# A change to a kernel

A Trainium2 kernel in raw Bass for eight cores. Each change is traced through the code before it is run; then its result is given, and at the end why.

## The inputs

The reference program's inputs, by name, type and shape, before any split over the cores:

~~~text
x: float32 [16, 128, 256]
cond_2048: float32 [16, 256]
L0_cond_Wq: float32 [128, 128]
L0_cond_Wk: float32 [128, 128]
L0_cond_Wv: float32 [128, 128]
L0_cond_b: float32 [1]
L0_attn_w_kv_down: float32 [256, 64]
L0_attn_w_kv_up_k: float32 [64, 256]
L0_attn_w_kv_up_v: float32 [64, 256]
L0_attn_w_q_down: float32 [256, 128]
L0_attn_w_q_up: float32 [128, 256]
L0_attn_w_k_rope: float32 [256, 16]
L0_attn_w_q_rope: float32 [256, 16]
L0_attn_w_out: float32 [256, 256]
L0_cond2_coupling: float32 [256, 256]
L0_cond2_bias: float32 [256]
L0_ffn_gate_w: float32 [256, 768]
L0_ffn_up_w: float32 [256, 768]
L0_ffn_down_w: float32 [768, 256]
L0_ffn_gate_scale: float32 [768]
L0_ffn_up_scale: float32 [768]
L0_ffn_down_scale: float32 [256]
L1_cond_W_ih: float32 [256, 768]
L1_cond_W_hh: float32 [256, 768]
L1_cond_b_ih: float32 [768]
L1_cond_b_hh: float32 [768]
L1_attn_qkv_w: float32 [768, 256]
L1_attn_qkv_norm_w: float32 [256]
L1_attn_proj_w: float32 [256, 256]
L1_attn_proj_norm_w: float32 [256]
L1_attn_norm_w: float32 [256]
L1_attn_s: float32 [16]
L1_ffn_w_gate_up: float32 [1408, 256]
L1_ffn_w_down: float32 [256, 704]
~~~

## The kernel

This version passes the check below. Parts that the changes do not touch are left out, as marked.

~~~python
import itertools
import math
from collections import defaultdict
from contextlib import ExitStack
import numpy as np
from concourse import mybir
F32, BF16 = mybir.dt.float32, mybir.dt.bfloat16
I32 = mybir.dt.int32
ALU = mybir.AluOpType
ACT = mybir.ActivationFunctionType
AX = mybir.AxisListType
P = 128
CORES = 8
ALL_B = 16
B, S, D = ALL_B // CORES, 128, 256
# ... lines 16 to 19 left out
def tiles_of(nc, ctx, loads):
    return {name: ctx.enter_context(nc.sbuf_tensor(name, shape, F32)) for name, shape, _ in loads}
def count_of(loads):
    return 16 * sum(len(sources) for _, _, sources in loads)
def load(sp, io, tiles, loads, done):
    for name, shape, sources in loads:
        for n, source in enumerate(sources):
            tile = tiles[name][:, n] if len(sources) > 1 else tiles[name][:]
            src = io[source] if len(io[source].shape) > 1 else io[source].partition_broadcast(P)
            sp.dma_start(tile, src).then_inc(done, 16)
def leading(tile, pattern, **sizes):
    return tile.bitcast(BF16)[:, 1::2].rearrange(pattern, **sizes)
def attention_stage(nc, io, x1, scan, ready, next_loaded, last, last_loaded):
    assert B == 2, "the batches of a core are the two halves of the free dimension"
    UNITS = 8
    HEADS = 4 * UNITS
# ... lines 36 to 38 left out
    MAX_AT = {3: (8, 9)} | {k: (k + 6,) for k in range(4, HEADS - 6)}
    STACKS = [(0, False, 0), (0, False, 1), (0, True, 0), (0, True, 1), (1, False, None), (1, True, None),
              (2, False, None), (2, True, None), (3, False, None), (3, True, None)]
    FRONT = {0: 0, 1: 7, 2: 3, 3: 5, 4: 0, 5: 7}
    STACK_AFTER = {3: 6, 5: 7, 7: 8, 9: 9}
    NEEDED = {0: 3, 1: 4, 2: 6, 3: 6, 4: 8, 5: 8, 6: 10, 7: 10}
    USERS = [user for k in range(HEADS) for user in
             [("head", k)] + ([("stack", STACK_AFTER[k])] if k in STACK_AFTER else [])]
# ... lines 47 to 57 left out
    with ExitStack() as ctx:
# ... lines 59 to 66 left out
        wv, stack_cols = first[:, 2 * P:3 * P], first[:, 3 * P:3 * P + 4]
# ... lines 68 to 72 left out
        ident_b, ident_f = last["ident"], last["ident_f"]
# ... lines 74 to 78 left out
        wvu = sb("a_wvu", [KVC, 256])
        wout = sb("a_wout", [P, 2, 256])
        wout_lead, wout_rest = (
            leading(wout[:].rearrange("p c n -> p (c n)"), "p (c n) -> p c n", c=2), sb("a_wout_rest", [P, 2, 256], BF16))
        p1 = sb("a_p1", [P, 4, 2, 256])
        k2, q2 = sb("a_k2", [P, 4, 2, P]), sb("a_q2", [P, 4, 2, P])
        stack_q, stack_k = (t[:].rearrange("p g a s -> p (g a s)").bitcast(BF16).rearrange(
            "p (g a t) -> p g a t", g=4, a=2) for t in (q2, k2))
        t16 = sb("a_t16", [2, 2, B * 256])
        t_hi = sb("a_t_hi", [2, B * 256], BF16)
        aux_rows = sb("a_aux_rows", [2, B, 256], BF16)
        x_in, x_m = sb("a_x_in", [P, 2, 256]), sb("a_x_m", [P, 2, 256])
        hi = sb("a_hi", [P, 2, 512], BF16)
        v1_hi = sb("a_v1_hi", [P, 4, H, DH1 + 1], BF16)
        v1_mid = sb("a_v1_mid", [P, 4, H, DH1 + 1], BF16)
        q_max = sb("a_q_max", [P, 2, 256], BF16)
        nm = sb("a_nm", [P, 2, 4, 2])
        mcol = sb("a_mcol", [P, 2, 2, 4, 32], BF16)
        p1_mid = sb("a_p1_mid", [P, 4, 2, 256], BF16)
        p1_hi = leading(p1[:].rearrange("p r a t -> p (r a t)"), "p (r a t) -> p r a t", r=4, a=2)
        rec = sb("a_rec", [P, 2, 2, 4])
        y = sb("a_y", [P, 2, 2, P])
        kvl, ql = sb("a_kvl", [KVC, 256]), sb("a_ql", [P, 256])
        rope_turned, rope = sb("a_rope_turned", [ROPE, 256]), sb("a_rope", [P, 2, 256])
        k2_mid, q2_mid = sb("a_k2_mid", [P, 4, 2, P], BF16), sb("a_q2_mid", [P, 4, 2, P], BF16)
        k2_hi, q2_hi = (leading(t[:].rearrange("p g a s -> p (g a s)"), "p (g a s) -> p g a s", g=4, a=2)
                        for t in (k2, q2))
        v2_hi, v2_mid = sb("a_v2_hi", [P, 2, H, DH2 + 1], BF16), sb("a_v2_mid", [P, 2, H, DH2 + 1], BF16)
        nm2 = sb("a_nm2", [P, 2, 4])
        mcol2 = sb("a_mcol2", [P, 2, 4, 32], BF16)
        max2 = sb("a_max2", [P, 2, P], BF16)
        p2, p2_mid = sb("a_p2", [P, 2, 4, P]), sb("a_p2_mid", [P, 2, 4, P], BF16)
        p2_hi = leading(p2[:].rearrange("p a g s -> p (a g s)"), "p (a g s) -> p a g s", a=2, g=4)
        rec2 = sb("a_rec2", [P, 2, 4])
        o2 = sb("a_o2", [P, 2, H, DH2])
        o2t, o2t_rest = sb("a_o2t", [P, 2, 2, P]), sb("a_o2t_rest", [P, 2, 2, P], BF16)
        o2t_lead = leading(o2t[:].rearrange("p c a n -> p (c a n)"), "p (c a n) -> p c a n", c=2, a=2)
        ps = ctx.enter_context(nc.psum_tensor("a_ps", [P, 8, 512], F32))
        v_bank, turned = ps[:, 6, :], ps[:, 3, 0:P].bitcast(BF16)
        sums = [ps[:, 0, :], ps[:, 7, :]]
        loaded, setup, consts_ready = sem("a_loaded"), sem("a_setup"), sem("a_consts_ready")
        row_loaded, first_loaded, others_loaded = sem("a_row_loaded"), sem("a_first_loaded"), sem("a_others_loaded")
        x_loaded, ident_loaded, early_loaded = sem("a_x_loaded"), sem("a_ident_loaded"), sem("a_early_loaded")
        r_c_loaded = sem("a_r_c_loaded")
        mask_loaded, x_m_ready, c_hi_ready = sem("a_mask_loaded"), sem("a_x_m_ready"), sem("a_c_hi_ready")
        halves_ready, magic_ready, rounded = sem("a_halves_ready"), sem("a_magic_ready"), sem("a_rounded")
        rests_ready, iota_ready = sem("a_rests_ready"), sem("a_iota_ready")
        lag_ready, neg_s_ready, decay_ready = sem("a_lag_ready"), sem("a_neg_s_ready"), sem("a_decay_ready")
        proj, hi_ready, mid_ready = sem("a_proj"), sem("a_hi_ready"), sem("a_mid_ready")
        v_proj, v_ready, v_hi_ready = sem("a_v_proj"), sem("a_v_ready"), sem("a_v_hi_ready")
        p1m_ready, p2m_ready, v2_hi_ready = sem("a_p1m_ready"), sem("a_p2m_ready"), sem("a_v2_hi_ready")
        q2_mid_ready, k2_mid_ready = sem("a_q2_mid_ready"), sem("a_k2_mid_ready")
        s1, max_done = sem("a_s1"), sem("a_max_done")
        mcol_hi, mcol_ready, mrow, qmax_ready = sem("a_mcol_hi"), sem("a_mcol_ready"), sem("a_mrow"), sem("a_qmax_ready")
        s2, p1_ready, p1_used = sem("a_s2"), sem("a_p1_ready"), sem("a_p1_used")
        y_ready, o2t_rest_ready, wout_rest_ready = sem("a_y_ready"), sem("a_o2t_rest_ready"), sem("a_wout_rest_ready")
        lat, lat_ready = sem("a_lat"), sem("a_lat_ready")
        rope_turned_ready, rope_done, rope_ready = sem("a_rope_turned_ready"), sem("a_rope_done"), sem("a_rope_ready")
        kq2, kq2_ready = sem("a_kq2"), sem("a_kq2_ready")
        v2p, v2_ready = sem("a_v2p"), sem("a_v2_ready")
        t1, red2_done, mcol2_hi, max2_done = sem("a_t1"), sem("a_red2_done"), sem("a_mcol2_hi"), sem("a_max2_done")
        mrow2, max2_ready = sem("a_mrow2"), sem("a_max2_ready")
        t2, p2_ready, o2_done, o2_ready = sem("a_t2"), sem("a_p2_ready"), sem("a_o2_done"), sem("a_o2_ready")
        o2t_done, o2t_ready, y2 = sem("a_o2t_done"), sem("a_o2t_ready"), sem("a_y2")
        chain, pool_chain, x1_loaded = sem("a_chain"), sem("a_pool_chain"), sem("a_x1_loaded")
        aux_ready, aux_k_ready, pick_ready, wout_loaded = sem("a_aux_ready"), sem("a_aux_k_ready"), sem("a_pick_ready"), sem("a_wout_loaded")
        SETUP, CONSTS_READY = 6, 1
        block = ctx.enter_context(nc.Block())
        CONSTS = [(pick_f, "pick"), (rope_w, "rope_w"), (turns, "turns"),
                  (spread, "spread"), (wkvd, "wkvd"), (wqd, "wqd"), (wku, "wku"), (wqu, "wqu"), (wvu, "wvu")]
        EARLY, COLUMNS, LATER = SCAN_LOADS[:1], SCAN_LOADS[1:2], SCAN_LOADS[2:]
        magic = magic_of(last)
        gru = [(scan["g_ih"], ready["ih_hi"], ready["ih_mid"]), (scan["c_w"], ready["hh_hi"], ready["hh_mid"])]
        w_f, w8 = scan["g_w_f"], ready["w8"]
        CHUNKS, CHUNK = 3, 2 * FF0 // 3
        QK_ORDER = [(0, False), (1, False), (0, True), (1, True), (2, False), (3, False), (2, True), (3, True)]
        QK_BANKS = (4, 5, 6, 7, 6, 7, 6, 7)
        def heads2(u):
            gp, rp, par = u // 4, u // 2 % 2, u % 2
            return gp, rp, par
# ... lines 159 to 168 stand in the diff
            sp.dma_start(others[:], io["others"]).then_inc(others_loaded, 16)
            load(sp, io, scan, EARLY, r_c_loaded)
            sp.dma_start(wout[:], io["wout"]).then_inc(wout_loaded, 16)
            for tile, name in CONSTS:
                sp.dma_start(tile[:], io[name]).then_inc(loaded, 16)
            load(sp, io, scan, LATER, next_loaded)
            sp.dma_start(x1[:], io["x_fsb"]).then_inc(x1_loaded, 16)
            load(sp, io, last, LAST_LOADS, last_loaded)
        @block.gpsimd
        def _(pool):
            pool.memset(v1_hi[:], 1.0).then_inc(setup, 1)
            pool.memset(mcol[:], 0.0).then_inc(setup, 1)
            pool.memset(v1_mid[:], 0.0).then_inc(setup, 1)
            pool.memset(v2_hi[:], 1.0).then_inc(setup, 1)
            pool.memset(v2_mid[:], 0.0).then_inc(setup, 1)
            pool.memset(mcol2[:], 0.0).then_inc(setup, 1)
            pool.memset(last["ones"][:], 1.0).then_inc(iota_ready, 1)
            pool.memset(last["minus_round"][:], -ROUND).then_inc(iota_ready, 1)
            pool.iota(lag[:], [[1, P]], base=0, channel_multiplier=-1,
                      allow_small_or_imprecise_dtypes=True).then_inc(iota_ready, 1)
            pool.wait_ge(row_loaded, 16)
            nc.gpsimd.tensor_copy(aux_k[:], aux_f).then_inc(aux_k_ready, 1)
            pool.wait_ge(iota_ready, 3)
            nc.gpsimd.tensor_scalar(causal[:], lag[:], 0.0, None, ALU.is_ge).then_inc(lag_ready, 1)
            pool.wait_ge(lag_ready, 1)
            nc.gpsimd.tensor_scalar(lag[:], lag[:], 0.0, None, ALU.max).then_inc(lag_ready, 1)
            pool.wait_ge(ident_loaded, 16)
            nc.gpsimd.tensor_copy(ident_b[:], ident_f[:]).then_inc(consts_ready, 1)
            linked = [0]
            def link(ins):
                linked[0] += 1
                ins.then_inc(pool_chain, 1)
                pool.wait_ge(pool_chain, linked[0])
            pool.wait_ge(early_loaded, count_of(COLUMNS))
            scan_constants(nc, scan, ready, link)
            def split_max(u):
                pool.wait_ge(max_done, 4 * u + 4)
                if u >= 2:
                    pool.wait_ge(mrow, u - 1)
                cols = mcol[:, u % 2, :, :, :]
                negated = nm[:, u % 2, :, :].rearrange("p j a -> p a j")
                nc.gpsimd.tensor_copy(cols[:, :, :, 26], negated).then_inc(mcol_hi, 1)
                pool.wait_ge(mcol_hi, u + 1)
                nc.gpsimd.tensor_tensor(cols[:, :, :, 27], negated, cols[:, :, :, 26],
                                        ALU.subtract).then_inc(mcol_ready, 1)
            def p1_rest(k):
                pool.wait_ge(p1_ready, k + 1)
                if k >= 4:
                    pool.wait_ge(p1_used, k - 3)
                nc.gpsimd.tensor_tensor(p1_mid[:, k % 4], p1[:, k % 4], p1_hi[:, k % 4],
                                        ALU.subtract).then_inc(p1m_ready, 1)
            def scan_weights(n):
                cols = slice(n % CHUNKS * CHUNK, (n % CHUNKS + 1) * CHUNK)
                flat = "p c n -> p (c n)"
                if n < 2 * CHUNKS:
                    w, gru_hi, gru_mid = gru[n // CHUNKS]
                    pool.wait_ge(halves_ready, n // CHUNKS + 1)
                    part = nc.gpsimd.tensor_tensor(gru_mid[:].rearrange(flat)[:, cols], w[:].rearrange(flat)[:, cols],
                                                   gru_hi[:].rearrange(flat)[:, cols], ALU.subtract)
                elif n < 3 * CHUNKS:
                    pool.wait_ge(magic_ready, 1)
                    part = nc.gpsimd.tensor_tensor(w_f[:, 0, cols], w_f[:, 0, cols], magic[:, 0, cols], ALU.add)
                else:
                    pool.wait_ge(rests_ready, n - CHUNKS + 1)
                    part = nc.gpsimd.tensor_tensor(w8[:, 0, cols], w_f[:, 0, cols], magic[:, 0, cols], ALU.subtract)
                part.then_inc(rests_ready, 1)
            pool.wait_ge(setup, SETUP)
            split_max(0)
            c_f, c_hi, c_mid = scan["r_c"], ready["c_hi"], ready["c_mid"]
            pool.wait_ge(c_hi_ready, 1)
            nc.gpsimd.tensor_tensor(c_mid[:], c_f[:], c_hi[:], ALU.subtract).then_inc(c_hi_ready, 1)
            for k in range(HEADS):
                p1_rest(k)
                if k % 4 == 0 and k // 4 + 1 < UNITS:
                    split_max(k // 4 + 1)
            pool.wait_ge(wout_loaded, 16)
            nc.gpsimd.tensor_tensor(wout_rest[:], wout[:], wout_lead, ALU.subtract).then_inc(wout_rest_ready, 1)
            for n in range(2 * CHUNKS):
                scan_weights(n)
            def k2_rest(g):
                pool.wait_ge(kq2_ready, QK_ORDER.index((g, True)) + 1)
                nc.gpsimd.tensor_tensor(k2_mid[:, g], k2[:, g], k2_hi[:, g], ALU.subtract).then_inc(k2_mid_ready, 1)
            def split_max2(u):
                gp, rp, par = heads2(u)
                pool.wait_ge(red2_done, u + 1)
                if u >= 2:
                    pool.wait_ge(mrow2, u - 1)
                cols = mcol2[:, par, 2 * rp:2 * rp + 2, 4 * gp:4 * gp + 4].rearrange("p j (g two) -> p j g two", two=2)
                negated = nm2[:, par, :].rearrange("p (j g) -> p j g", j=2)
                nc.gpsimd.tensor_copy(cols[:, :, :, 0], negated).then_inc(mcol2_hi, 1)
                pool.wait_ge(mcol2_hi, u + 1)
                nc.gpsimd.tensor_tensor(cols[:, :, :, 1], negated, cols[:, :, :, 0],
                                        ALU.subtract).then_inc(max2_done, 1)
            k2_rest(0)
            k2_rest(1)
            split_max2(0)
            beside = iter(range(2 * CHUNKS, 4 * CHUNKS))
            scan_weights(next(beside))
            split_max2(1)
            k2_rest(2)
            k2_rest(3)
            split_max2(2)
            for u in range(UNITS):
                pool.wait_ge(p2_ready, u + 1)
                if u >= 2:
                    pool.wait_ge(o2_done, u - 1)
                nc.gpsimd.tensor_tensor(p2_mid[:, u % 2], p2[:, u % 2], p2_hi[:, u % 2],
                                        ALU.subtract).then_inc(p2m_ready, 1)
                if u + 3 < UNITS:
                    split_max2(u + 3)
                if u in (2, 4, 5):
                    scan_weights(next(beside))
            for n in beside:
                scan_weights(n)
        @block.tensor
        def _(pe):
            pe.wait_ge(setup, 1)
            warm = v1_hi[:].rearrange("p m h d -> p (m h d)")
# ... lines 287 to 292 stand in the diff
                w = w_stack[is_k][0] if g == 0 else w_stack[is_k][1][:, g - 1, :]
                if is_k:
                    nc.tensor.matmul(out, w, x_m[:, batches, :], start=True, stop=False)
                    mm = nc.tensor.matmul(out, aux_k[:], aux_rows[:, batches, :], start=False, stop=True)
                else:
                    mm = nc.tensor.matmul(out, w, x_in[:, batches, :], start=True, stop=True)
                mm.then_inc(proj, 1)
            def bank_released(user):
                at = place_of[user] - 3
                if at < 0:
                    return
                kind, n = USERS[at]
                if kind == "head":
                    pe.wait_ge(p1_ready, n + 1)
                else:
                    pe.wait_ge(mid_ready, n + 1)
            def scores_for_max(k):
                u, j = k // 4, k % 4
                if k >= 2:
                    pe.wait_ge(max_done, k - 1)
                rows = slice(32 * j, 32 * j + 32)
                for qt in range(2):
                    mm = nc.tensor.matmul(ps[:, 1 + k % 2, qt * 256:(qt + 1) * 256],
                                          stack_q[rows, u // 2, u % 2, qt * P:(qt + 1) * P],
                                          stack_k[rows, u // 2, u % 2, :], start=True, stop=True)
                mm.then_inc(s1, 1)
            def max_rows(u):
                pe.wait_ge(mcol_ready, u + 1)
                if u >= 1:
                    pe.wait_ge(qmax_ready, u)
                for qt in range(2):
                    mm = nc.tensor.transpose(turned[:, qt * P:(qt + 1) * P],
                                             mcol[:, u % 2, qt, :, :], ident_b[:])
                mm.then_inc(mrow, 1)
            def scores_for_exp(k):
                u, j = k // 4, k % 4
                if j == 0:
                    pe.wait_ge(qmax_ready, u + 1)
                bank_released(("head", k))
                rows = slice(32 * j, 32 * j + 32)
                for kc in range(2):
                    mm = nc.tensor.matmul(ps[:, bank_of(("head", k)), kc * 256:(kc + 1) * 256],
                                          stack_k[rows, u // 2, u % 2, kc * P:(kc + 1) * P],
                                          q_max[rows, u % 2, :], start=True, stop=True)
                mm.then_inc(s2, 1)
            def values(k):
                u, j = k // 4, k % 4
                g, par = u // 2, u % 2
                if j == 0 and u >= 2:
                    pe.wait_ge(y_ready, u - 1)
                pe.wait_ge(p1m_ready, k + 1)
                terms = ((p1_hi, v1_hi), (p1_hi, v1_mid), (p1_mid, v1_hi))
                for qt in range(2):
                    at = (qt * 4 + j) * (DH1 + 1)
                    for kc in range(2):
                        for n, (pr, v) in enumerate(terms):
                            mm = nc.tensor.matmul(sums[u % 2][:, at:at + DH1 + 1],
                                                  pr[:, k % 4, kc, qt * P:(qt + 1) * P],
# ... lines 351 to 382 stand in the diff
            scores_for_exp(1)
# ... lines 384 to 389 stand in the diff
            scores_for_max(7)
            for k in range(3, HEADS):
                if k % 4 == 3 and k // 4 + 1 < UNITS:
                    max_rows(k // 4 + 1)
                scores_for_exp(k)
                for n in MAX_AT.get(k, ()):
                    if n % 4 == 0:
                        pe.wait_ge(mid_ready, NEEDED[n // 4])
                    scores_for_max(n)
                if k in STACK_AFTER:
                    bank_released(("stack", STACK_AFTER[k]))
                    stack(STACK_AFTER[k])
# ... lines 402 to 407 stand in the diff
                                          start=kc == 0, stop=kc == 1)
                return mm
            pe.wait_ge(loaded, 16 * len(CONSTS))
            pe.wait_ge(max_done, HEADS)
            pe.wait_ge(qmax_ready, UNITS)
            pe.wait_ge(y_ready, UNITS - 1)
            over_time(1, ROPE, rope_w, 0)
            for k in range(HEADS - LAG, HEADS):
                values(k)
            over_time(2, KVC, wkvd, 0)
            pe.wait_ge(y_ready, UNITS)
            over_time(1, ROPE, rope_w, 1).then_inc(lat, 1)
            over_time(2, KVC, wkvd, 1).then_inc(lat, 1)
            over_time(3, P, wqd, 0)
            over_time(3, P, wqd, 1).then_inc(lat, 1)
            pe.wait_ge(rope_turned_ready, 1)
            for is_k in range(2):
                mm = nc.tensor.matmul(ps[:, 0, is_k * 256:(is_k + 1) * 256], spread[:, is_k, :], rope_turned[:],
                                      start=True, stop=True)
            mm.then_inc(rope_done, 1)
            def queries_keys(n):
                g, is_k = QK_ORDER[n]
                if n >= 4:
                    pe.wait_ge(kq2_ready, n - 1)
                if is_k:
                    mm = nc.tensor.matmul(ps[:, QK_BANKS[n], 0:256], wku[:, g, :], kvl[:], start=True, stop=True)
                else:
                    mm = nc.tensor.matmul(ps[:, QK_BANKS[n], 0:256], wqu[:, g, :], ql[:], start=True, stop=True)
                mm.then_inc(kq2, 1)
            def scores2_for_max(u):
                gp, rp, par = heads2(u)
                if u >= 1:
                    pe.wait_ge(red2_done, u)
                for g in (2 * gp, 2 * gp + 1):
                    for j in (2 * rp, 2 * rp + 1):
                        rows = slice(32 * j, 32 * j + 32)
                        mm = nc.tensor.matmul(ps[:, j % 2, g % 2 * P:(g % 2 + 1) * P], q2_hi[rows, g, par, :],
                                              k2_hi[rows, g, par, :], start=True, stop=True)
                mm.then_inc(t1, 1)
            def max_rows2(u):
                pe.wait_ge(max2_done, u + 1)
                if u >= 1:
                    pe.wait_ge(max2_ready, u)
                nc.tensor.transpose(turned[:, 0:P], mcol2[:, u % 2, :, :], ident_b[:]).then_inc(mrow2, 1)
            def scores2_for_exp(u):
                gp, rp, par = heads2(u)
                pe.wait_ge(max2_ready, u + 1)
                if u == 0:
                    pe.wait_ge(pick_ready, 1)
                if u % 4 == 0:
                    pe.wait_ge(q2_mid_ready, 2 * gp + 2)
                    pe.wait_ge(k2_mid_ready, 2 * gp + 2)
                if u == 1:
                    pe.wait_ge(kq2_ready, 8)
                if u >= 2:
                    pe.wait_ge(p2_ready, u - 1)
                for g in (2 * gp, 2 * gp + 1):
                    for n, (kk, qq) in enumerate(((k2_hi, q2_hi), (k2_hi, q2_mid), (k2_mid, q2_hi), (None, None))):
                        for j in (2 * rp, 2 * rp + 1):
                            rows = slice(32 * j, 32 * j + 32)
                            out = ps[:, 4 + 2 * (u % 2) + j % 2, g % 2 * P:(g % 2 + 1) * P]
                            if n < 3:
                                nc.tensor.matmul(out, kk[rows, g, par, :], qq[rows, g, par, :], start=n == 0, stop=False)
                            else:
                                mm = nc.tensor.matmul(out, pick_b[rows, g, :], max2[rows, par, :], start=False, stop=True)
                mm.then_inc(t2, 1)
            def values2(u):
                gp, rp, par = heads2(u)
                pe.wait_ge(p2m_ready, u + 1)
                if u == 0:
                    pe.wait_ge(v2_ready, 1)
                if u >= 1:
                    pe.wait_ge(o2_ready, u)
                for i in range(4):
                    at = i * (DH2 + 1)
                    head = 4 * (2 * gp + i % 2) + 2 * rp + i // 2
                    for n, (pr, v) in enumerate(((p2_hi, v2_hi), (p2_hi, v2_mid), (p2_mid, v2_hi))):
                        mm = nc.tensor.matmul(ps[:, 2, at:at + DH2 + 1], pr[:, par, i, :],
                                              v[:, par, head, :], start=n == 0, stop=n == 2)
                mm.then_inc(o2_done, 1)
# ... lines 488 to 550 left out
        def _(act):
            act.dma_start(rows[:], io["rows"]).then_inc(row_loaded, 16)
            act.dma_start(first[:], io["first"]).then_inc(first_loaded, 16)
            act.preload_act_table(ACT.Exp)
            act.wait_ge(first_loaded, 16)
            def stack_hi(n):
                act.wait_ge(proj, n + 1)
                if n >= 2:
                    act.wait_ge(mid_ready, n - 1)
# ... lines 560 to 565 left out
            act.wait_ge(v_proj, 2)
            nc.scalar.activation(v1_hi[:, :, :, 0:DH1], v_bank.rearrange("p (m h d) -> p m h d", m=4, d=DH1),
# ... lines 568 to 571 left out
            for k in range(HEADS):
# ... lines 573 to 579 left out
                if k in STACK_AFTER:
                    stack_hi(STACK_AFTER[k])
# ... lines 582 to 585 left out
            for w, gru_hi, _ in gru:
# ... lines 587 to 619 left out
        def _(dve):
# ... lines 621 to 630 left out
            dve.wait_ge(x_loaded, 16)
            dve.wait_ge(mask_loaded, 16)
            for par in range(2):
                nc.vector.scalar_tensor_tensor(out=x_m[:, par, :], in0=x_in[:, par, :], scalar=inv_root,
# ... lines 635 to 641 left out
            def row_max(k):
# ... lines 643 to 646 left out
                nc.vector.tensor_reduce(nm[:, u % 2, j, :], ps[:, 1 + k % 2, :].rearrange("p (a t) -> p a t", a=2),
                                        AX.X, ALU.max, negate=True).then_inc(max_done, 1)
# ... lines 649 to 654 left out
            def normalise(u):
# ... lines 656 to 659 left out
                nc.vector.tensor_tensor(
                    y[:, :, par, 32 * g:32 * g + 32].rearrange("p a (j d) -> p a j d", j=4), o[:, :, :, 0:DH1],
                    rec[:, u % 2, :, :].unsqueeze(3).broadcast_to([P, 2, 4, DH1]), ALU.mult).then_inc(y_ready, 1)
            def stack_mid(n):
                g, is_k, _ = STACKS[n]
# ... lines 665 to 667 left out
                nc.vector.scalar_tensor_tensor(out=stack[:, g, batches_of(n)].rearrange("p a t -> p (a t)"),
                                               in0=hi[:, n % 2, cols], scalar=mid, in1=ps[:, bank_of(("stack", n)), cols],
                                               op0=ALU.mult, op1=ALU.add).then_inc(mid_ready, 1)
            dve.wait_ge(first_loaded, 16)
# ... lines 672 to 679 left out
            nc.vector.tensor_tensor(v1_mid[:, :, :, 0:DH1], v_bank.rearrange("p (m h d) -> p m h d", m=4, d=DH1),
# ... lines 681 to 687 left out
            for k in range(3, HEADS):
                if k % 4 == 3 and k // 4 + 1 < UNITS:
                    add_max(k // 4 + 1)
                if k - 1 in STACK_AFTER:
                    stack_mid(STACK_AFTER[k - 1])
# ... lines 693 to 706 left out
            for _ in float8_magic(0):
# ... lines 708 to 728 left out
            def normalise2(u):
# ... lines 730 to 733 left out
                out = nc.vector.tensor_tensor(
                    o2[:, par, 8 * gp:8 * gp + 8, :].rearrange("p (g j) d -> p j g d", g=2)[:, 2 * rp:2 * rp + 2],
                    o[:, :, 0:DH2].rearrange("p (j g) d -> p j g d", j=2),
                    rec2[:, u % 2, :].rearrange("p (j g) -> p j g", j=2).unsqueeze(3).broadcast_to([P, 2, 2, DH2]),
# ... lines 738 to 796 left out
LAST_BANK = 1
# ... lines 798 to 813 left out
def last_tiles_of(nc, ctx):
# ... lines 815 to 818 left out
    for name, (shape, dt) in shapes.items():
        last[name] = ctx.enter_context(nc.sbuf_tensor("l_" + name, shape, dt))
# ... lines 821 to 823 left out
    last["block"] = ctx.enter_context(nc.sbuf_tensor("l_block", [P, sum(words.values())], F32))
# ... lines 825 to 921 left out
def scan_stage(nc, x1, hidden, tiles, ready, last, layers):
# ... lines 923 to 942 left out
    with ExitStack() as ctx:
# ... lines 944 to 976 left out
        ps = ctx.enter_context(nc.psum_tensor("s_ps", [P, 8, 512], F32))
# ... lines 978 to 983 left out
        def gates_of(bank, tile):
            return ps[:, bank + tile % 2, 0:4 * N].rearrange("p (c s b) -> p c s b", c=4, b=B)
        prep, drive_ready = sem("s_prep"), sem("s_drive_ready")
        coef_ready, float8_done = sem("s_coef_ready"), sem("g_float8_done")
        tanh_ready, sq_ready, mid_ready = sem("r_tanh_ready"), sem("r_sq_ready"), sem("r_mid_ready")
# ... lines 989 to 1065 left out
        def _(sp):
            for half in range(2):
                layers["sync"](sp, half)
        @block.gpsimd
        def _(pool):
            TS, TT = nc.gpsimd.tensor_scalar, nc.gpsimd.tensor_tensor
            def osc(t, i):
                h_i = rec[:, row(t), q_at(i) + 1, :].unsqueeze(1).broadcast_to([P, 2, W])
# ... lines 1074 to 1080 left out
                if i == 0:
# ... lines 1082 to 1084 left out
                    q_pair = rec[:, row(t), q_at(0), :].unsqueeze(1).broadcast_to([P, 2, W])
# ... lines 1086 to 1122 left out
        def _(act):
# ... lines 1124 to 1133 left out
            def last_weights(step):
# ... lines 1135 to 1170 left out
                if 0 <= n < len(BLOCKS):
# ... lines 1172 to 1176 left out
                    if w is qkv and at < 2 * D:
                        block_in = block_in.rearrange("p (h d) -> p h d", d=DH2).unsqueeze(2).broadcast_to([P, H // 2, 2, DH2])
# ... lines 1179 to 1204 left out
        def _(pe):
            def fill(group):
# ... lines 1207 to 1211 left out
                for n, d in enumerate((drive_hi, drive_mid, drive_lo)):
                    nc.tensor.matmul(ps[:, FIELD_BANK, at:at + 4 * W * FILL_STEPS], ident[:],
                                     d[:, steps, :].unsqueeze(2).broadcast_to([P, FILL_STEPS, 4, W]),
                                     start=n == 0, stop=n == 2, skip_group_check=True)
            def osc(t, i):
# ... lines 1217 to 1227 left out
                pe.wait_ge(mid_ready, 4 * t + i + 1)
# ... lines 1229 to 1261 left out
            def last_weights(step):
                pieces = [(ROUND1 + 1 + r, r, range(2), D) for r in range(R1)]
                pieces += [(ROUND2 + 1 + n, R1 + n, range((width + P - 1) // P), width)
                           for n, (_, _, width) in enumerate(PIECES)]
# ... lines 1266 to 1280 left out
                if 0 <= row < R1 + R2:
# ... lines 1282 to 1284 left out
                    for part in range(3):
                        mm = nc.tensor.matmul(last_bank[:, row % 4 * P:(row % 4 + 1) * P],
                                              scale_parts[:, part, row:row + 1].broadcast_to([P, P]), ident[:],
# ... lines 1288 to 1320 left out
            def inputs(tile):
                if tile > 1:
                    pe.wait_ge(h_ready, (tile - 1) * TILE)
                for bank, at in ((RZ_BANK, 0), (N_BANK, 4)):
                    for part in range(3):
                        nc.tensor.matmul(gates_of(bank, tile).rearrange("p c s b -> p c (s b)"), ident[:],
                                         b_parts[:, part, at:at + 4].unsqueeze(2).broadcast_to([P, 4, N]),
# ... lines 1328 to 1339 left out
            def gated(tile, at):
# ... lines 1341 to 1346 left out
                for _ in range(matmuls):
# ... lines 1348 to 1355 left out
        def _(dve):
# ... lines 1357 to 1387 left out
            def tanh_rest(t, i):
                dve.wait_ge(tanh_ready, 4 * t + i + 1)
                TT(th_mid[:].rearrange("p (c b) -> p c b", c=2), th[:].rearrange("p (c b) -> p c b", c=2), th_hi,
                   ALU.subtract).then_inc(mid_ready, 1)
# ... lines 1392 to 1446 left out
            def per_feature(scales, width):
                return scales.unsqueeze(2).broadcast_to([P, width, N])
# ... lines 1449 to 1472 left out
            def last_weights(step):
# ... lines 1474 to 1477 left out
                def phase(first, count):
                    return step - first if first <= step < first + count else None
# ... lines 1480 to 1521 left out
                if (n := phase(DECAY, H // 2)) is not None:
                    heads = last["decay"][:, 2 * n:2 * n + 2]
                    ins = TT(heads, heads, last["causal"][:].unsqueeze(1).broadcast_to([P, 2, P]), M)
# ... lines 1525 to 1583 left out
def last_layers(nc, ctx, x2, hidden, x3, last, out, stored):
    T, N = HALF_STEPS, HALF_STEPS * B
    UNITS, DEPTH = 4 * B, 4
# ... lines 1587 to 1647 left out
    BESIDE = {"sizes": (LAST_BANK, 0), "o": (LAST_BANK, 256), "proj": (LAST_BANK, 256)}
    ALONE = {"sizes": 7, "qk": 0, "v": 4, "scores": 0, "o": 6, "y": 4, "proj": 5, "x3": 7, "conv": 6, "xq": 4,
             "gate_up": 0, "hq": 5, "down": 0}
    def place(ps, half, name, n=0):
        bank, at = BESIDE.get(name, (LAST_BANK, 0)) if half == 0 else (ALONE[name] + n, 0)
        return ps[:, bank, at:]
# ... lines 1654 to 2088 left out
    def sync(sp, half):
        sp.wait_ge(o_ready, half + 1)
        for b in range(B):
            sp.dma_start(out[b, steps(half), :], o[b * T:(b + 1) * T, half, :]).then_inc(stored, 16)
        if half == 1:
            sp.wait_ge(stored, 2 * B * 16)
# ... lines 2095 to 2117 left out
def _arrays(v, all_cond):
# ... lines 2119 to 2130 left out
    a["rows"] = np.concatenate([np.broadcast_to(v["cond_2048"].reshape(1, -1), (2, B * 256)), aux_k.reshape(2, P),
                                less_hi, np.broadcast_to(v["L0_cond_b"].reshape(1, 1), (2, 1))], 1)
# ... lines 2133 to 2192 left out
    for core in range(CORES):
# ... lines 2194 to 2204 left out
~~~

## The check

Each version is built for the chip and then run in the instruction-level simulator with its race detector on. The run must end, and the outputs must be finite and agree with the reference within bounds. A version can fail by a data race, a semaphore race, a deadlock, NaN or inf, wrong values, a read of memory that it has not written, or a refusal by the build. The simulator fills memory that was never written with NaN and refuses most reads of bytes that still belong to an earlier tile.

## Change 1, to the kernel above

~~~diff
--- before.py
+++ after.py
@@ -159,10 +159,10 @@
         @block.sync
         def _(sp):
             sp.dma_start(x_in[:], io["x_cbt"]).then_inc(x_loaded, 16)
+            sp.wait_ge(x_loaded, 16)
+            sp.wait_ge(first_loaded, 16)
             sp.dma_start(mask_s[:].rearrange("p b s -> p (b s)"), io["cond_row"].partition_broadcast(P))\
                 .then_inc(mask_loaded, 16)
-            sp.wait_ge(x_loaded, 16)
-            sp.wait_ge(first_loaded, 16)
             sp.wait_ge(mask_loaded, 16)
             sp.dma_start(ident_f[:], io["ident_f"]).then_inc(ident_loaded, 16)
             load(sp, io, scan, COLUMNS, early_loaded)
@@ -287,6 +287,10 @@
             def keep_busy(bank, count):
                 for _ in range(count):
                     nc.tensor.matmul(ps[:, bank, :], warm[:, 0:P], warm[:, 0:512], start=True, stop=True)
+            def keep_clock(count):
+                for _ in range(count):
+                    nc.tensor.matmul(ps[:, 3, P:4 * P], ident_b[:], ident_b[:].unsqueeze(1).broadcast_to([P, 3, P]),
+                                     start=True, stop=True)
             def stack(n):
                 g, is_k, _ = STACKS[n]
                 out, batches = ps[:, bank_of(("stack", n)), columns_of(n)], batches_of(n)
@@ -351,32 +355,34 @@
                                                   v[:, 2 * par + kc, 4 * g + j, :], start=kc == 0 and n == 0,
                                                   stop=kc == 1 and n == len(terms) - 1)
                 mm.then_inc(p1_used, 1)
-            keep_busy(1, 6)
+            keep_busy(1, 9)
             pe.wait_ge(x_loaded, 16)
             pe.wait_ge(first_loaded, 16)
             stack(0)
             stack(1)
+            def value_projection(ms):
+                for m in ms:
+                    mm = nc.tensor.matmul(v_bank[:, m * P:(m + 1) * P], x_in[:, m // 2, (m % 2) * P:(m % 2 + 1) * P],
+                                          wv, start=True, stop=True)
+                mm.then_inc(v_proj, 1)
+            value_projection((0, 1))
+            value_projection((2, 3))
             pe.wait_ge(aux_k_ready, 1)
             pe.wait_ge(aux_ready, 4)
             pe.wait_ge(x_m_ready, 1)
             stack(2)
             pe.wait_ge(x_m_ready, 2)
             stack(3)
-            def value_projection(ms):
-                for m in ms:
-                    mm = nc.tensor.matmul(v_bank[:, m * P:(m + 1) * P], x_in[:, m // 2, (m % 2) * P:(m % 2 + 1) * P],
-                                          wv, start=True, stop=True)
-                mm.then_inc(v_proj, 1)
             pe.wait_ge(mid_ready, NEEDED[0])
             scores_for_max(0)
             scores_for_max(1)
-            value_projection((0, 1))
             scores_for_max(2)
-            value_projection((2, 3))
             scores_for_max(3)
             pe.wait_ge(others_loaded, 16)
             stack(4)
             pe.wait_ge(consts_ready, CONSTS_READY)
+            pe.wait_ge(mid_ready, 3)
+            keep_clock(2)
             max_rows(0)
             scores_for_exp(0)
             pe.wait_ge(mid_ready, NEEDED[1])
@@ -384,6 +390,7 @@
             scores_for_max(4)
             scores_for_max(5)
             stack(5)
+            keep_clock(1)
             pe.wait_ge(v_ready, 1)
             scores_for_exp(2)
             scores_for_max(6)
@@ -402,6 +409,7 @@
                 if k == LAG:
                     pe.wait_ge(mid_ready, 5)
                 values(k - LAG)
+                keep_clock(0 if k in STACK_AFTER else 1 if k <= max(STACK_AFTER) else 2)
             def over_time(at, out, w, par):
                 for kc in range(2):
                     mm = nc.tensor.matmul(ps[0:out, at, par * P:(par + 1) * P], w[:, kc], y[:, kc, par, :],
~~~

### Trace

1. The hunks in order.
 - Sync queue: the waits on `x_loaded` and `first_loaded` move ahead of the `mask_s` DMA.
 - New `keep_clock(count)`: matmuls of `ident_b` into `ps[:, 3, P:4 * P]`, which is bank 3, fp32 columns 128 to 511.
 - `keep_busy(1, 9)` replaces 6 matmuls into bank 1.
 - `value_projection` (bank 6, `v_proj`) moves ahead of stacks 2 and 3.
 - A wait `mid_ready` >= 3 and `keep_clock(2)` come before `max_rows(0)`.
 - `keep_clock(1)` follows `stack(5)`.
 - In the head loop, after `values(k - LAG)`: count 0, 1 or 2.

2. Can the sync waits form a cycle? `first_loaded` comes from the ACT queue's second DMA, issued before any ACT wait. `x_loaded` comes from the DMA just above. Neither needs the mask, so the mask only arrives later, and DVE still waits for `mask_loaded`.

3. Extra `keep_busy` matmuls read `warm` (`v1_hi`) after `setup` >= 1. ACT overwrites `v1_hi` only after `act.wait_ge(v_proj, 2)`, whose increments are later on PE. Matmuls complete in program order, so the reads are done. Bank 1 is next written by PE itself in `scores_for_max(0)`.

4. Moved projection: its operands `x_in` and `wv` (in `first`) are covered by the two waits before `stack(0)`. Does bank 6 have a user at that point? `FRONT` values are 0, 7, 3, 5, 0, 7, which look like the banks of stacks 0 to 5, with no 6 among them. `scores_for_exp(2)` still follows `v_ready` >= 1. `v_proj` still reaches 2, and no new wait depends on anything later on PE.

5. `keep_clock` operands: `ident_b` is BF16 and written by Pool under `consts_ready`; PE waits for `CONSTS_READY` first. The moving operand is 3 * 128 = 384 columns, equal to the output's 512 - 128. The output ends exactly at the bank's end. Clearing bits in bank 3 harms no open sum: the transposes into `turned` do not accumulate.

6. Who else uses bank 3? `turned = ps[:, 3, 0:P]`, and apparently stack 2. At the first call `mid_ready` >= 3 covers stacks 0 to 2, released before the write. At `keep_clock(1)`, `scores_for_exp(0)` has already waited `qmax_ready` >= 1, so the reader of unit 0's turned maxima is finished.

7. Does the loop give the same protection? `max_rows(u)` writes `turned` and increments `mrow`; the reader signals `qmax_ready`. DVE calls `add_max(k // 4 + 1)` at k % 4 == 3; its body is left out. PE takes `qmax_ready` >= u + 1 only in `scores_for_exp` with `j == 0`, one iteration later. By hand:
 - k=3: `max_rows(1)`; 3 is in `STACK_AFTER`, count 0.
 - k=4: waits `qmax_ready` >= 2, count 1, safe. k=6: still safe.
 - k=7: `max_rows(2)`, in `STACK_AFTER`, count 0. k=8: waits 3, safe.
 - k=11: `max_rows(3)`; 11 is not in `STACK_AFTER` and exceeds 9, so count 2, writing bank 3 in the same iteration.

8. Does another wait at k=11 cover it? `max_rows(3)` itself waits `qmax_ready` >= 3, the previous unit. `scores_for_exp(11)` has j=3, so it waits only for `bank_released`, head 8's `p1_ready` 9. `scores_for_max(17)` waits `max_done` >= 16; `split_max(3)` already needed 16 before `mcol_ready` reached 4, so that count precedes the `add_max(3)` read. `values(11 - LAG)` waits `p1m_ready` for an older head. Only LAG % 4 == 3 would add a `y_ready` wait, and that is for the unit two back, whose inputs finished about five iterations earlier. LAG and the DVE placement of `normalise` are left out, but nothing printed orders the unit 3 read.

9. Do disjoint columns save it? The Trainium skill's PSUM page says that two engines on one bank and quadrant collide even at different addresses, TensorE write against VectorE read included. `keep_clock` covers all 128 partitions, so every quadrant meets the read of `turned`. The same pattern returns at k=15, 19, 23 and 27; k=31 has no `max_rows`.

10. After the loop, `over_time(3, ...)` follows in PE order and after `qmax_ready` >= UNITS, so it adds nothing.

11. Weighing: the loads, projection and warm-up hold. The loop's `keep_clock(2)` at k=11 writes bank 3 with no printed wait on the reader of `turned`. The expected first failure is a PSUM bank conflict between PE and DVE, reported as a data race; the values themselves would not be overwritten.

Verdict before the run: it fails with a data race (chance of passing: 9 in 100).

### Result

The version failed with a data race.

~~~text
PsumBankConflict: PSUM bank conflict (core 0): DVE READ(a_ps) and the earlier PE WRITE(a_ps) both use PSUM bank 3, partitions 0-31, and nothing orders them: the earlier instruction is PE instruction #214 and engine DVE is only synchronized with PE instructions through #196.
Prior Instruction I-628 :  PE Matmult out=[dt.float32@a_ps_set+1664:[[4096, 128], [1, 384]]] in=[dt.bfloat16@l_ident_set:[[128, 128], [0, 3], [1, 128]], dt.bfloat16@l_ident_set:[[128, 128], [1, 128]]] start_tensor_calc=True stop_tensor_calc=True tile_size=(128, 128) tile_position=(0, 0) 
Current Instruction I-1763 : DVE TensorTensor wait:S[a_mrow]>=4 out=[dt.bfloat16@a_q_max_set+256:[[512, 128], [1, 256]]] in=[dt.bfloat16@a_ps_set+3072:[[8192, 128], [1, 256]], dt.bfloat16@a_q2_set+768:[[2048, 128], [1, 256]]] op=AluOpType.add  update:S[a_qmax_ready]++1
~~~

## Trying a fix

Step 7 found it: DVE's read under `a_mrow` >= 4 is unit 3's `turned`, and PE #214 is the second `keep_clock(2)` matmul at k=11. PE has to take `qmax_ready` >= `k // 4 + 2` before writing bank 3 wherever `max_rows` ran that iteration, k=15, 19, 23 and 27 included.

~~~diff
--- before.py
+++ after.py
@@ -410,4 +410,6 @@
                     pe.wait_ge(mid_ready, 5)
                 values(k - LAG)
+                if k % 4 == 3 and k // 4 + 1 < UNITS:
+                    pe.wait_ge(qmax_ready, k // 4 + 2)
                 keep_clock(0 if k in STACK_AFTER else 1 if k <= max(STACK_AFTER) else 2)
             def over_time(at, out, w, par):
~~~

The wait orders the read of `turned` before the clock matmuls. It asks for the count that `scores_for_exp(k + 1)` takes as the very next PE action, so it adds no dependence and no deadlock. At k=31 the guard is false, so count 9 is never awaited. Other iterations already hold their unit's count. The remaining risk is a second fault in left-out lines, such as a bank 3 user not printed; that weighs little. Chance of passing: 91 in 100.

The patched version passed the check.

The run confirms that the wait orders these bank 3 accesses in the simulator; the patched version was not run on a chip. The patch cures the fault. It gives up fillers during DVE's read at k=11, 15, 19, 23 and 27; at k=3 and 7 the count is 0, so the wait guards no filler. The forecast's "very next PE action" is exact only there: at the other five k, two fillers come between, so its "adds no dependence" is too strong there: those fillers now wait for DVE's read. The other hunks were not tested alone.

## Why change 1 failed

The rule is in the Trainium skill's PSUM page and in the message: two engines may not use one bank and quadrant unordered, even at disjoint columns.

In the kernel at the top PE's next printed write to bank 3 after `max_rows(3)` is `max_rows(4)`, behind `pe.wait_ge(qmax_ready, u)`. On a chip an overlap raises `PSUM_COLLISION` and may give DVE wrong maxima (not run).

The trace in hindsight. The forecast was right, by the right cause: the data race named in step 11 is the one reported, and the patched version passed with only a wait added.

Step 8 is false in "head 8's `p1_ready` 9". `USERS` ends there head 9, stack 9, head 10, head 11, so three places back is head 9 and the wait is `p1_ready` >= 10. It still does not wait on the unit 3 read. Step 7's "only" is too strong: `max_rows(u + 1)` and the wait for `UNITS` after the loop also require that count, but later, so the finding at k=11 stands.

Step 8's "about five iterations earlier" concerns `y_ready`: `values` of head 4u waits for unit u - 2, whose last head is 4u - 5. The left-out placement of `normalise` leaves open only whether DVE signals that `y_ready` after its unit 3 read. The message settles that doubt: nothing orders this pair. Step 4's "look like the banks" also rests on left-out lines.

To carry over. When filler matmuls are added to a bank and quadrant that another engine reads or writes, check at each call, also in the very iteration that produces the data, that a wait orders the two accesses; spare columns of the same bank and quadrant give no protection.
